# A change to a kernel

A Trainium2 kernel in raw Bass. Each change is traced through the code before it is run; then its result is given, and at the end why.

## The inputs

From the reference program:

~~~python
kernel_name = 'mk_adj_preln_d2_adj_r2_510ff8'
_drawn_inputs = setup_inputs
def setup_inputs(seed: int=0):
    np.random.seed(seed)
    _w = jnp.asarray
    def _rec_inputs():
        import jax
        import jax.numpy as jnp
        _gk = jax.random.key(seed)
        x = -0.000929 + 1 * jax.random.normal(jax.random.fold_in(_gk, 1), (4096, 128), jnp.float32)
        _a = jax.random.bernoulli(jax.random.fold_in(_gk, 2), 0.00390625, (4096, 4096))
        _a = jnp.logical_or(_a, jnp.eye(4096, dtype=bool))
        _af = _a.astype(jnp.float32)
        _af = _af * jax.random.uniform(jax.random.fold_in(_gk, 3), (4096, 4096), jnp.float32, 0.05, 1)
        adj = _af
        return (x, adj)
    x, adj = _rec_inputs()
    def _L0_gnn_setup():
        import jax, jax.numpy as jnp
        import numpy as np
        N = 4096
        H = 128
        key = jax.random.key(seed)
        k_x, k_A, k_W = jax.random.split(key, 3)
        x = jax.random.normal(k_x, (N, H), dtype=jnp.float32)
        A = jax.random.uniform(k_A, (N, N), dtype=jnp.float32)
        alpha = jnp.array([0.5], dtype=jnp.float32)
        bound = 1.0 / np.sqrt(H)
        W = jax.random.uniform(k_W, (H, H), dtype=jnp.float32, minval=-bound, maxval=bound)
        b = jnp.zeros((H,), dtype=jnp.float32)
        t = jnp.zeros((1,), dtype=jnp.float32)
        return {'t': t, 'x': x, 'A': A, 'alpha': alpha, 'W': W, 'b': b}
    _L0_gnn_all = _L0_gnn_setup()
    _L0_gnn_in = {k: v for k, v in _L0_gnn_all.items() if k in ('t', 'alpha', 'W', 'b')}
    del _L0_gnn_all
    def _L1_gnn_setup():
        import jax, jax.numpy as jnp
        import numpy as np
        def _lap_mul(A, x):
            d = 1.0 / jnp.sqrt(jnp.sum(A, axis=-1))
            return d[:, None] * (A @ (d[:, None] * x))
        key = jax.random.key(seed)
        k1, k2, k3, k4, k5, k6 = jax.random.split(key, 6)
        N, D_IN, D_OUT = (2048, 128, 128)
        x = jax.random.normal(k1, (N, D_IN), dtype=jnp.float32)
        A = jax.random.uniform(k2, (N, N), dtype=jnp.float32)
        s1 = 1.0 / np.sqrt(D_IN)
        W1 = jax.random.uniform(k3, (D_IN, D_OUT), minval=-s1, maxval=s1, dtype=jnp.float32)
        b1 = jax.random.uniform(k4, (D_OUT,), minval=-s1, maxval=s1, dtype=jnp.float32)
        W2 = jax.random.uniform(k5, (D_IN, D_OUT), minval=-s1, maxval=s1, dtype=jnp.float32)
        b2 = jax.random.uniform(k6, (D_OUT,), minval=-s1, maxval=s1, dtype=jnp.float32)
        return {'x': x, 'A': A, 'W1': W1, 'b1': b1, 'W2': W2, 'b2': b2, 'sigma': 1, 'k': 4}
    _L1_gnn_all = _L1_gnn_setup()
    _L1_gnn_in = {k: v for k, v in _L1_gnn_all.items() if k in ('W1', 'b1', 'W2', 'b2')}
    del _L1_gnn_all
    return {'x': x, 'adj': adj, 'L0_gnn_t': _L0_gnn_in['t'], 'L0_gnn_alpha': _L0_gnn_in['alpha'], 'L0_gnn_W': _L0_gnn_in['W'], 'L0_gnn_b': _L0_gnn_in['b'], 'L1_gnn_W1': _L1_gnn_in['W1'], 'L1_gnn_b1': _L1_gnn_in['b1'], 'L1_gnn_W2': _L1_gnn_in['W2'], 'L1_gnn_b2': _L1_gnn_in['b2']}
def setup_inputs(seed=0):
    import zlib
    import numpy as np
    out = dict(_drawn_inputs(seed))
    spreads = {'L0_gnn_b': (0.0, 0.1)}
    factors = {'L1_gnn_b1': 2.767}
    for name, (base, spread) in spreads.items():
        noise = np.random.default_rng([zlib.crc32(name.encode()), seed]).standard_normal(out[name].shape)
        drawn = base * np.exp(spread * noise) if base else spread * noise
        out[name] = jnp.asarray(drawn.astype(out[name].dtype))
    for name, factor in factors.items():
        out[name] = (out[name] * factor).astype(out[name].dtype)
    return out
~~~

## The kernel

This version passes the check below. Parts that the changes do not touch are left out, as marked.

~~~python
from contextlib import ExitStack
import concourse.bass as bass
from concourse import mybir
F32 = mybir.dt.float32
F32R = mybir.dt.float32r
U32 = mybir.dt.uint32
ALU = mybir.AluOpType
ACT = mybir.ActivationFunctionType
AX = mybir.AxisListType
P = 128
CHUNK = 512
K = CHUNK // P
SLOTS = 4
NEAR = 4
# ... lines 15 to 17 left out
LEAK = 0.1
DMA = 16
def graph_layers(nc, x_d, at_d, alpha_d, wt_d, b_d, w1_d, b1_d, w2_d, b2_d, ident_d, out_d, u_d):
    N, H = x_d.shape
    TILES = N // P
    CHUNKS = N // CHUNK
    GROUPS = TILES // K
    LAPS = GROUPS // SLOTS
    SWEEP = CHUNKS * GROUPS
    PAIRS = CHUNKS // 2
    assert H == P and CHUNKS % 2 == 0 and GROUPS == LAPS * SLOTS and PAIRS * 2 == 8
    x_tiles = x_d.rearrange("(t p) f -> p t f", p=P)
    out_tiles = out_d.rearrange("(t p) f -> p t f", p=P)
    u_tiles = u_d.rearrange("(t p) f -> p t f", p=P)
    with ExitStack() as ctx:
        def sb(name, shape, dt=F32):
            return ctx.enter_context(nc.sbuf_tensor(name, shape, dt))
        def sem(name):
# ... lines 36 to 45 stand in the diff
        b_row = sb("b_row", [P, P])
        b1_row = sb("b1_row", [P, P])
# ... lines 48 to 57 left out
        d_col = sb("d_col", [P, TILES])
        d2_col = sb("d2_col", [P, TILES])
# ... lines 60 to 63 left out
        pow_out = sb("pow_out", [P, 2, K])
# ... lines 65 to 68 left out
        prod_t = sb("prod_t", [P, CHUNK])
        deg_part = sb("deg_part", [P, CHUNK])
        work = sb("work", [P, K, P])
# ... lines 72 to 77 stand in the diff
        top8 = sb("top8", [P, K, TOP])
        idx8 = sb("idx8", [P, K, TOP], U32)
        dist_in = sb("dist_in", [P, K, NEAR])
        dist = sb("dist", [P, K, NEAR])
        sim_sum = sb("sim_sum", [P, K])
# ... lines 83 to 105 stand in the diff
        ps_q = psum[:, BANK_Q, :]
        x_in = sem("x_in")
        small_in = [sem(f"small_in{i}") for i in range(8)]
# ... lines 109 to 114 stand in the diff
        rstd_ready = sem("rstd_ready")
        h_norm = sem("h_norm")
# ... lines 117 to 131 stand in the diff
        zt_split = sem("zt_split")
        z_done = sem("z_done")
        q_psum = sem("q_psum")
        q_split = sem("q_split")
        q_done = sem("q_done")
        z_staged = sem("z_staged")
        pair_ready = sem("pair_ready")
        pair_free = sem("pair_free")
        row_ready = sem("row_ready")
        row_free = sem("row_free")
        dist_wanted = sem("dist_wanted")
        dist_ready = sem("dist_ready")
# ... lines 144 to 149 stand in the diff
        near_ready = sem("near_ready")
        stored = [sem(f"stored{s}") for s in range(2)]
# ... lines 152 to 157 stand in the diff
            return t[:, bass.ds(i, 1)] if not isinstance(i, int) else t[:, i:i + 1]
        def cols(t, c):
            return t[:, bass.ds(c * CHUNK, CHUNK)] if not isinstance(c, int) else t[:, c * CHUNK:(c + 1) * CHUNK]
        def over_features(v):
            return v.unsqueeze(2).to_broadcast([P, K, P])
        def over_tiles(v):
            return v.unsqueeze(1).to_broadcast([P, K, P])
        def wait_apart(eng, what, value):
            eng.wait_ge(what, value)
# ... lines 167 to 195 stand in the diff
                pe.wait_ge(h_ready, g + 1)
                if g >= 2:
                    pe.wait_ge(ht_ready, g - 1)
                for k in range(K):
                    last = nc.tensor.transpose(psum[:, BANK_T + g % 2, k * P:(k + 1) * P], feat_a[:, g * K + k, :], ident[:, :])
                last.then_inc(ht_psum, 1)
            def stream(sweep, c, par, feat, between):
                first = isinstance(c, int) and c == 0
# ... lines 204 to 219 stand in the diff
            def weights(n, rhs):
                pe.wait_ge(w_used, n + 1)
                for k in range(K):
                    last = nc.tensor.matmul(ps_w[:, k, :], prod_t[:, k * P:(k + 1) * P], rhs[:, :], start=True, stop=True)
                return last
            def finish1(c, g):
                if g == 1:
                    pe.wait_ge(y1_ready, c + 1)
                    weights(c, wt)
                    for k in range(K):
# ... lines 230 to 236 stand in the diff
                    pe.wait_ge(z_ready, c + 1)
                    pe.wait_ge(z_done, c + 1)
                    for k in range(K):
                        last = nc.tensor.transpose(ps_t[:, k * P:(k + 1) * P], norm[:, k, :], ident[:, :])
                    last.then_inc(zt_psum, 1)
                if g == 5:
# ... lines 243 to 276 stand in the diff
                        pe.wait_ge(pair_free, (i * K + k) * PAIRS + (q + 1))
                        parts = ((pick[:, :], z_norm), (z_hi_now[:, k, :], z_hi), (z_hi_now[:, k, :], z_lo),
# ... lines 279 to 291 stand in the diff
                                          (b_row, b_d), (b1_row, b1_d), (b2_row, b2_d))):
                act.dma_start(to[:, :], of).then_inc(small_in[i], DMA)
            free_at_first(act, h1_ready, sq_ready)
            for par in range(2):
                act.sem_inc(stored[par], DMA)
            def h_of(g):
                act.wait_ge(h_norm, g + 1)
                nc.scalar.activation(feat_a[:, g * K:(g + 1) * K, :], h1[:, g * K:(g + 1) * K, :], ACT.Relu).then_inc(h_ready, 1)
            def ht_of(g):
                act.wait_ge(ht_psum, g + 1)
                nc.scalar.activation(cols(h_t, g), psum[:, BANK_T + g % 2, :], ACT.Copy, scale=beta[:, 0:1]).then_inc(ht_ready, 1)
            for g in range(GROUPS):
                h_of(g)
# ... lines 305 to 340 stand in the diff
            def rows_of(i, before):
                for k in range(K):
                    act.wait_ge(row_free, i * K + (k + 1))
                    for half_row in range(2):
# ... lines 345 to 351 stand in the diff
                        last = nc.scalar.activation(part, part, ACT.Copy, scale=-1.0)
                    last.then_inc(row_ready, 1)
                    if k == 1 and before:
                        similarities(i - 1, False)
            rows_of(0, False)
# ... lines 357 to 373 stand in the diff
            dve.drain()
            for t in range(TILES):
                nc.vector.bn_aggr(mean_var[:, t, :], stats[:, t, :])
            dve.drain()
            nc.vector.tensor_scalar(var_eps[:, :], mean_var[:, :, 1], LN_EPS, None, ALU.add).then_inc(var_ready, 1)
            dve.wait_ge(small_in[0], DMA)
            nc.vector.tensor_scalar(beta[:, :], alpha[:, :], -1.0, 1.0, ALU.mult, ALU.add)
            dve.wait_ge(rstd_ready, 1)
            for t in range(TILES):
                last = nc.vector.tensor_scalar(h1[:, t, :], x_sb[:, t, :], mean_var[:, t, 0:1], rstd0[:, t:t + 1],
                                               ALU.subtract, ALU.mult)
                if t % K == K - 1:
                    last.then_inc(h_norm, 1)
            def row_sums(c, g):
                dve.drain()
# ... lines 389 to 404 left out
            def finish1_a(c):
                dve.wait_ge(w_ready, c + 1)
                nc.vector.tensor_copy(tiles(deg, c), ps_deg)
                nc.vector.tensor_copy(pow_in[:, 1, :], ps_deg)
                nc.vector.tensor_scalar(out_deg[:, :], ps_deg, alpha[:, 0:1], beta[:, 0:1], ALU.mult, ALU.add)
                dve.drain()
                nc.vector.tensor_scalar(deg_zero[:, :], out_deg[:, :], 0.0, None, ALU.is_equal)
                dve.drain()
                nc.vector.tensor_tensor(deg_safe[:, :], out_deg[:, :], deg_zero[:, :], ALU.add)
                dve.drain()
                nc.vector.reciprocal(inv_deg[:, :], deg_safe[:, :])
                nc.vector.tensor_scalar(deg_zero[:, :], deg_zero[:, :], -1.0, 1.0, ALU.mult, ALU.add)
                dve.drain()
                nc.vector.tensor_tensor(inv_deg[:, :], inv_deg[:, :], deg_zero[:, :], ALU.mult)
                dve.drain()
                nc.vector.tensor_tensor(work[:, :, :], ps_w, over_features(inv_deg[:, :]), ALU.mult).then_inc(w_used, 1)
                dve.drain()
                nc.vector.tensor_tensor(work[:, :, :], work[:, :, :], over_tiles(b_row[:, :]), ALU.add)
                dve.drain()
                nc.vector.scalar_tensor_tensor(out=tiles(x_sb, c), in0=work[:, :, :], scalar=0.0, in1=tiles(x_sb, c),
                                               op0=ALU.max, op1=ALU.add)
                dve.drain()
                for k in range(K):
                    nc.vector.bn_stats(stats[:, k, :], tile_at(x_sb, c * K + k)[:, 0])
                dve.drain()
                for k in range(K):
                    nc.vector.bn_aggr(mean_var[:, k, :], stats[:, k, :])
                dve.drain()
                dve.wait_ge(h1_ready, c + 1)
                nc.vector.tensor_scalar(pow_in[:, 0, :], mean_var[:, 0:K, 1], LN_EPS, None, ALU.add).then_inc(pow_wanted, 1)
            def finish1_b(c):
                dve.wait_ge(pow_ready, c + 1)
                for k in range(K):
# ... lines 438 to 443 stand in the diff
                    mix(before, par)
                for g in range(GROUPS):
                    row_sums(c, g)
                    if before is not None and g == 1:
# ... lines 448 to 453 stand in the diff
            with dve.Fori(0, CHUNKS // 2 - 1) as i:
                sums_of(i * 2 + 1, i * 2, 0)
# ... lines 456 to 482 stand in the diff
                for k in range(K):
                    wait_apart(dve, row_ready, i * K + (k + 1))
                    nc.vector.max(top8[:, k, :], rows[:, k % 2, :])
                    dve.drain()
                    nc.vector.max_index(idx8[:, k, :], top8[:, k, :], rows[:, k % 2, :]).then_inc(row_free, 1)
                    if k == 2 and before:
                        degrees(i - 1)
                dve.drain()
                nc.vector.tensor_copy(tiles(near, i), idx8[:, :, 0:NEAR])
                nc.vector.tensor_scalar(dist_in[:, :, :], top8[:, :, 0:NEAR], -1.0, SIM_EPS, ALU.mult, ALU.add).then_inc(dist_wanted, 1)
            def degrees(i):
                dve.wait_ge(sim_ready, i + 1)
                nc.vector.tensor_reduce(sim_sum[:, :], tiles(sim, i), AX.X, ALU.add)
                dve.drain()
                nc.vector.tensor_tensor(sim_deg[:, :], sim_sum[:, :], tiles(deg, i), ALU.add).then_inc(deg2_wanted, 1)
            search(0, False)
            with dve.Fori(1, GROUPS) as i:
                search(i, True)
# ... lines 501 to 509 stand in the diff
                        row = gathered[:, par, k * NEAR + j, :]
                        if j == 0:
                            last = nc.vector.tensor_scalar(near_sum[:, k, :], row, s, None, ALU.mult)
                        else:
                            last = nc.vector.scalar_tensor_tensor(out=near_sum[:, k, :], in0=row, scalar=s, in1=near_sum[:, k, :],
                                                                  op0=ALU.mult, op1=ALU.add)
# ... lines 516 to 547 stand in the diff
            nc.gpsimd.memset(pick[P // 2:P // 2 + 1, :].bitcast(F32), 1.0)
            pool.drain()
# ... lines 550 to 552 left out
            with pool.Fori(0, CHUNKS) as c:
                pool.wait_ge(pow_wanted, c + 1)
                nc.gpsimd.tensor_tensor(pow_out[:, :, :], pow_in[:, :, :],
                                        neg_half[:, 0:2 * K].rearrange("p (a k) -> p a k", a=2), ALU.pow).then_inc(pow_ready, 1)
            def stage(i, k):
# ... lines 558 to 582 stand in the diff
                    wait_apart(pool, idx_ready, i * 2 + (par + 1))
                    for m in range(K * NEAR):
                        nc.gpsimd.indirect_dma_start(
                            out=gathered[:, par, m, :], out_offset=None, in_=u_d,
                            in_offset=bass.IndirectOffsetOnAxis(ap=idx_now[:, par, m:m + 1], axis=0)).then_inc(rows_in[par], DMA)
# ... lines 588 to 612 left out
~~~

## The check

Each version is built for the chip and then run in the instruction-level simulator with its race detector on. The run must end, and the outputs must be finite and agree with the reference within bounds. A version can fail by a data race, a semaphore race, a deadlock, NaN or inf, wrong values, a read of memory that it has not written, or a refusal by the build. The simulator fills memory that was never written with NaN and refuses most reads of bytes that still belong to an earlier tile.

## Change 1, to the kernel above

~~~diff
--- before.py
+++ after.py
@@ -36,10 +36,10 @@
             return ctx.enter_context(nc.semaphore(name))
         x_sb = sb("x_sb", [P, TILES, P])
         h1 = sb("h1", [P, TILES, P])
-        feat_a = sb("feat_a", [P, TILES, P])
         ring = sb("ring", [P, SLOTS, K, CHUNK])
         ident = sb("ident", [P, P])
         ones = sb("ones", [P, P])
+        zeros = sb("zeros", [P, CHUNK])
         wt = sb("wt", [P, P])
         w1 = sb("w1", [P, P])
         w2 = sb("w2", [P, P])
@@ -72,6 +72,7 @@
         norm = sb("norm", [P, K, P])
         square = sb("square", [P, K, P])
         z_sq_t = sb("z_sq_t", [P, CHUNK])
+        feat_now = sb("feat_now", [P, K, P])
         z_hi_now = sb("z_hi_now", [P, K, P], F32R)
         z_lo_now = sb("z_lo_now", [P, K, P], F32R)
         pick = sb("pick", [P, P], F32R)
@@ -83,23 +84,29 @@
         sim_deg = sb("sim_deg", [P, K])
         idx_now = sb("idx_now", [P, 2, K * NEAR], U32)
         KB = 1024
-        arena = sb("arena", [P, 80 * KB // 4])
-        arena_at = nc.sbuf_base - 80 * KB
+        arena = sb("arena", [P, 112 * KB // 4])
+        arena_at = nc.sbuf_base - 112 * KB
         def region(name, offset, shape, dt=F32):
-            return nc.alloc_sbuf_tensor_at(name, shape, dt, offset=arena_at + offset)
-        feat_b = region("feat_b", 0, [P, TILES, P])
-        h_t = region("h_t", 16 * KB, [P, N])
+            return nc.alloc_sbuf_tensor_at(name, shape, dt, offset=arena_at + offset * KB)
+        h_t = region("h_t", 32, [P, N])
+        acc = region("acc", 48, [P, K, CHUNK])
+        feat_a = region("feat_a", 64, [P, TILES, P])
+        feat_b = [region(f"feat_b_{x}", o, [P, TILES, P], F32R) for x, o in (("hi", 0), ("lo", 16))]
+        a_parts2 = [region(f"a2_{x}", o, [P, 2, K, CHUNK], F32R) for x, o in (("hi", 80), ("lo", 96))]
+        z_hi = region("z_hi", 32, [P, N], F32R)
+        z_lo = region("z_lo", 48, [P, N], F32R)
+        z_norm = region("z_norm", 64, [P, N], F32R)
         rows = region("rows", 0, [P, 2, N])
-        z_hi = region("z_hi", 32 * KB, [P, N], F32R)
-        z_lo = region("z_lo", 48 * KB, [P, N], F32R)
-        acc = region("acc", 64 * KB, [P, K, CHUNK])
-        z_norm = region("z_norm", 64 * KB, [P, N], F32R)
-        gathered = region("gathered", 32 * KB, [P, 2, K * NEAR, P])
-        near_sum = region("near_sum", 48 * KB, [P, K, P])
-        x1_b2 = region("x1_b2", 50 * KB, [P, K, P])
-        out_sb = region("out_sb", 52 * KB, [P, 2, K, P])
+        feat_c = [region(f"feat_c_{x}", o, [P, TILES, P], F32R) for x, o in (("hi", 80), ("lo", 96))]
+        a_parts3 = [region(f"a3_{x}", o, [P, 2, K, CHUNK], F32R) for x, o in (("hi", 0), ("lo", 16))]
+        gathered = region("gathered", 32, [P, 2, K * NEAR, P])
+        y_all = region("y_all", 48, [P, N])
+        near_sum = region("near_sum", 64, [P, K, P])
+        x1_b2 = region("x1_b2", 66, [P, K, P])
+        out_sb = region("out_sb", 68, [P, 2, K, P])
         psum = ctx.enter_context(nc.psum_tensor("psum", [P, 8, CHUNK], F32))
         BANK_W, BANK_DEG, BANK_T, BANK_Q = 2, 3, 4, 5
+        BANK_PAIRS = 4
         ps_w = psum[:, BANK_W, :].rearrange("p (k f) -> p k f", k=K)
         ps_deg = psum[:, BANK_DEG, 0:K]
         ps_t = psum[:, BANK_T, :]
@@ -109,6 +116,9 @@
         load_done = [sem(f"load_done{s}") for s in range(SLOTS)]
         pe_groups = sem("pe_groups")
         dve_groups = sem("dve_groups")
+        hi_ready = sem("hi_ready")
+        tile_in = [sem(f"tile_in{k}") for k in range(K)]
+        tile_used = sem("tile_used")
         unread = sem("unread")
         consts = sem("consts")
         var_ready = sem("var_ready")
@@ -117,15 +127,18 @@
         h_ready = sem("h_ready")
         ht_psum = sem("ht_psum")
         ht_ready = sem("ht_ready")
-        prod_ready = sem("prod_ready")
         y1_ready = sem("y1_ready")
         y_ready = sem("y_ready")
+        y_kept = sem("y_kept")
+        near_psum = sem("near_psum")
+        y3_ready = sem("y3_ready")
         w_ready = sem("w_ready")
         w_used = sem("w_used")
         pow_wanted = sem("pow_wanted")
         pow_ready = sem("pow_ready")
         norm_ready = sem("norm_ready")
         h1_ready = sem("h1_ready")
+        feat_b_ready = sem("feat_b_ready")
         z_ready = sem("z_ready")
         sq_ready = sem("sq_ready")
         zt_psum = sem("zt_psum")
@@ -144,6 +157,7 @@
         sim_ready = sem("sim_ready")
         deg2_wanted = sem("deg2_wanted")
         feat_ready = sem("feat_ready")
+        feat_c_ready = sem("feat_c_ready")
         u_stored = sem("u_stored")
         idx_ready = sem("idx_ready")
         rows_in = [sem(f"rows_in{s}") for s in range(2)]
@@ -152,6 +166,8 @@
         def free_at_first(eng, *whats):
             for what in whats:
                 eng.sem_inc(what, 1)
+        EARLY = 2
+        at_tiles = at_d.rearrange("c g p (k n) -> g k p c n", k=K)
         def tiles(t, c):
             return t[:, bass.ds(c * K, K)] if not isinstance(c, int) else t[:, c * K:(c + 1) * K]
         def tile_at(t, i):
@@ -167,29 +183,50 @@
             eng.sem_inc(unread, 1)
         def tiles_of(d, c):
             return tiles(d, c)
+        def early_tile(k):
+            return ring[:, SLOTS // 2 + k // 2, (k % 2) * EARLY:(k % 2 + 1) * EARLY, :]
+        def arrived(eng, sweep, c, g):
+            before = sweep * CHUNKS * LAPS - (EARLY * LAPS if sweep == 2 else 0)
+            eng.wait_ge(load_done[g % SLOTS], (c * LAPS + (g // SLOTS + 1 + before)) * DMA)
+        def split_count(sweep, c, g):
+            return c * GROUPS + (g + 1 + ((sweep - 1) * SWEEP - (EARLY * GROUPS if sweep == 2 else 0)))
         block = ctx.enter_context(nc.Block())
         @block.sync
         def _(sp):
             for g in range(GROUPS):
                 sp.dma_start(x_sb[:, g * K:(g + 1) * K, :], x_tiles[:, g * K:(g + 1) * K, :]).then_inc(x_in, DMA)
             def load(sweep, c, g):
-                n = c * GROUPS + g + sweep * SWEEP
-                if sweep or not isinstance(c, int) or n >= SLOTS:
+                n = c * GROUPS + g + (sweep * SWEEP - (EARLY * GROUPS if sweep == 2 else 0))
+                if sweep == 0 and (not isinstance(n, int) or n >= SLOTS):
                     sp.wait_ge(pe_groups, n - SLOTS + 1)
-                    if sweep == 0:
-                        sp.wait_ge(dve_groups, n - SLOTS + 1)
-                    elif sweep == 1 and isinstance(c, int):
-                        sp.wait_ge(dve_groups, min(SWEEP, n - SLOTS + 1))
+                if sweep == 1 and isinstance(n, int) and n - SLOTS < SWEEP:
+                    sp.wait_ge(pe_groups, n - SLOTS + 1)
+                if not isinstance(n, int) or n >= SLOTS:
+                    sp.wait_ge(dve_groups, n - SLOTS + 1)
                 sp.dma_start(ring[:, g % SLOTS].rearrange("p k n -> p (k n)"),
                              at_d[c, g]).then_inc(load_done[g % SLOTS], DMA)
-            for sweep in range(3):
+            for sweep in range(2):
                 for g in range(GROUPS):
                     load(sweep, 0, g)
                 with sp.Fori(1, CHUNKS) as c:
                     for g in range(GROUPS):
                         load(sweep, c, g)
-        def arrived(eng, sweep, c, g):
-            eng.wait_ge(load_done[g % SLOTS], (c * LAPS + g // SLOTS + 1 + sweep * CHUNKS * LAPS) * DMA)
+            def load_tiles(i, first):
+                for k in range(K):
+                    if not first:
+                        sp.wait_ge(tile_used, i * K + k + 1 - K)
+                    sp.dma_start(early_tile(k), at_tiles[i, k][:, 0:EARLY, :]).then_inc(tile_in[k], DMA)
+            sp.wait_ge(dve_groups, 2 * SWEEP)
+            load_tiles(0, True)
+            with sp.Fori(1, GROUPS) as i:
+                load_tiles(i, False)
+            for g in range(GROUPS):
+                if g % SLOTS == SLOTS // 2 and g < SLOTS:
+                    sp.wait_ge(tile_used, TILES)
+                load(2, EARLY, g)
+            with sp.Fori(EARLY + 1, CHUNKS) as c:
+                for g in range(GROUPS):
+                    load(2, c, g)
         @block.tensor
         def _(pe):
             def transposes(g):
@@ -204,16 +241,31 @@
                 for g in range(GROUPS):
                     if sweep == 0 and first:
                         transposes(g)
-                    if sweep == 1 and first:
-                        pe.wait_ge(h1_ready, g + 2)
-                    if sweep == 2 and first:
-                        pe.wait_ge(feat_ready, g + 1)
                     arrived(pe, sweep, c, g)
                     for k in range(K):
                         t = g * K + k
                         last = nc.tensor.matmul(psum[:, par, :], feat[:, t, :], ring[:, g % SLOTS, k, :],
-                                                start=(t == 0), stop=(t == TILES - 1 and sweep < 2),
-                                                skip_group_check=(sweep == 2))
+                                                start=(t == 0), stop=(t == TILES - 1))
+                    last.then_inc(pe_groups, 1)
+                    if between is not None:
+                        between(g)
+            def stream_parts(sweep, c, par, feat, a_parts, between):
+                for g in range(GROUPS):
+                    if sweep == 1 and isinstance(c, int) and c == 0:
+                        pe.wait_ge(feat_b_ready, g + 2)
+                    if sweep == 2 and g == 0:
+                        pe.wait_ge(y_kept, c - 1)
+                    if sweep == 2 and isinstance(c, int) and c == EARLY:
+                        pe.wait_ge(feat_c_ready, g + 1)
+                    pe.wait_ge(hi_ready, split_count(sweep, c, g))
+                    for k in range(K):
+                        for m in range(2):
+                            nc.tensor.matmul(psum[:, par, :], feat[m][:, g * K + k, :], a_parts[0][:, g % 2, k, :],
+                                             start=(g == k == m == 0), stop=False)
+                    pe.wait_ge(dve_groups, split_count(sweep, c, g) + SWEEP)
+                    for k in range(K):
+                        last = nc.tensor.matmul(psum[:, par, :], feat[0][:, g * K + k, :], a_parts[1][:, g % 2, k, :],
+                                                start=False, stop=(g == GROUPS - 1 and k == K - 1))
                     last.then_inc(pe_groups, 1)
                     if between is not None:
                         between(g)
@@ -230,7 +282,7 @@
                         last = nc.tensor.matmul(ps_deg[:, k:k + 1], deg_part[:, k * P:(k + 1) * P], ones[:, 0:1], start=True, stop=True)
                     last.then_inc(w_ready, 1)
             def finish2(c, g):
-                if g == 1:
+                if g == 0:
                     pe.wait_ge(y_ready, c + 1)
                     weights(c + CHUNKS, w1).then_inc(w_ready, 1)
                 if g == 3:
@@ -243,34 +295,44 @@
                     pe.wait_ge(zt_split, c + 1)
                     pe.wait_ge(q_done, c + 1)
                     nc.tensor.matmul(ps_q, ones[:, :], z_sq_t[:, :], start=True, stop=True).then_inc(q_psum, 1)
-            def finish3(c, par, g):
-                if g == 4:
+            def finish3(c, g):
+                if g == 5:
                     pe.wait_ge(near_ready, c + 1)
-                    for k in range(K):
-                        last = nc.tensor.matmul(psum[:, par, k * P:(k + 1) * P], near_sum[:, k, :], ident[:, :],
-                                                start=False, stop=(k == K - 1), skip_group_check=True)
-                    last.then_inc(prod_ready, 1)
-                if g == 6:
-                    pe.wait_ge(y_ready, c + CHUNKS + 1)
+                    pe.wait_ge(y3_ready, c + 1)
+                    for k in range(K):
+                        last = nc.tensor.transpose(ps_t[:, k * P:(k + 1) * P], near_sum[:, k, :], ident[:, :])
+                    last.then_inc(near_psum, 1)
+                if g == 7:
+                    pe.wait_ge(y3_ready, c + 2)
                     weights(c + 2 * CHUNKS, w2).then_inc(w_ready, 1)
-            def run_sweep(sweep, feat, before, finish):
-                stream(sweep, 0, 0, feat, before)
-                with pe.Fori(0, CHUNKS // 2 - 1) as i:
-                    stream(sweep, i * 2 + 1, 1, feat, lambda g: finish(i * 2, 0, g))
-                    stream(sweep, i * 2 + 2, 0, feat, lambda g: finish(i * 2 + 1, 1, g))
-                stream(sweep, CHUNKS - 1, 1, feat, lambda g: finish(CHUNKS - 2, 0, g))
-            free_at_first(pe, zt_psum, q_psum, prod_ready)
+            free_at_first(pe, zt_psum, q_psum, near_psum)
+            def run_sweep(first, stream, before, finish):
+                stream(first, 0, before)
+                with pe.Fori(0, (CHUNKS - first) // 2 - 1) as i:
+                    for j in range(1, 3):
+                        stream(i * 2 + (first + j), j % 2, lambda g, c=i * 2 + (first + j), j=j: finish(c, g))
+                stream(CHUNKS - 1, 1, lambda g: finish(CHUNKS - 1, g))
             for i in range(1, 8):
                 pe.wait_ge(small_in[i], DMA)
             pe.wait_ge(consts, 1)
-            run_sweep(0, feat_a, None, lambda c, par, g: finish1(c, g))
-            run_sweep(1, feat_b, lambda g: finish1(CHUNKS - 1, g), lambda c, par, g: finish2(c, g))
+            run_sweep(0, lambda c, par, b: stream(0, c, par, feat_a, b), None, lambda c, g: finish1(c - 1, g))
+            run_sweep(0, lambda c, par, b: stream_parts(1, c, par, feat_b, a_parts2, b),
+                      lambda g: finish1(CHUNKS - 1, g), lambda c, g: finish2(c - 1, g))
             for g in range(GROUPS):
                 finish2(CHUNKS - 1, g)
             pe.wait_ge(z_done, CHUNKS + 1)
             pe.wait_ge(q_done, CHUNKS + 1)
             pe.wait_ge(w_used, 2 * CHUNKS + 1)
-            with pe.Fori(0, GROUPS) as i:
+            for b in range(EARLY):
+                nc.tensor.matmul(psum[:, b, :], zeros[:, 0:P], zeros[:, :], start=True, stop=False, skip_group_check=True)
+            def early(i, k):
+                pe.wait_ge(feat_ready, i + 1)
+                pe.wait_ge(tile_in[k], (i + 1) * DMA)
+                for b in range(EARLY):
+                    last = nc.tensor.matmul(psum[:, b, :], feat_now[:, k, :], early_tile(k)[:, b, :],
+                                            start=False, stop=False, skip_group_check=True)
+                last.then_inc(tile_used, 1)
+            def distances(i, lag):
                 for k in range(K):
                     pe.wait_ge(z_staged, i * K + (k + 1))
                     for q in range(PAIRS):
@@ -279,13 +341,25 @@
                                  (z_lo_now[:, k, :], z_hi))
                         for m, (lhs, rhs) in enumerate(parts):
                             for b in range(2):
-                                last = nc.tensor.matmul(psum[:, 2 * q + b, :], lhs, cols(rhs, 2 * q + b),
+                                last = nc.tensor.matmul(psum[:, BANK_PAIRS + 2 * (q % 2) + b, :], lhs, cols(rhs, 2 * q + b),
                                                         start=(m == 0), stop=(m == len(parts) - 1))
                         last.then_inc(pair_ready, 1)
-            pe.wait_ge(pair_free, (TILES + 1) * PAIRS)
-            run_sweep(2, feat_a, None, finish3)
-            for g in range(GROUPS):
-                finish3(CHUNKS - 1, 1, g)
+                    if lag:
+                        early(i - 2, k)
+            for i in range(2):
+                distances(i, False)
+            with pe.Fori(2, GROUPS) as i:
+                distances(i, True)
+            for i in range(GROUPS - 2, GROUPS):
+                for k in range(K):
+                    early(i, k)
+            pe.wait_ge(pair_free, TILES * PAIRS + 2)
+            pe.wait_ge(y_kept, EARLY)
+            run_sweep(EARLY, lambda c, par, b: stream_parts(2, c, par, feat_c, a_parts3, b),
+                      lambda g: finish3(0, g), lambda c, g: finish3(c - 2, g))
+            for c in range(CHUNKS - 2, CHUNKS):
+                for g in range(GROUPS):
+                    finish3(c, g)
         @block.scalar
         def _(act):
             for i, (to, of) in enumerate(((alpha, alpha_d), (ident, ident_d), (wt, wt_d), (w1, w1_d), (w2, w2_d),
@@ -305,36 +379,58 @@
                 if g >= 1:
                     ht_of(g - 1)
             ht_of(GROUPS - 1)
-            with act.Fori(0, CHUNKS) as c:
+            def features(c):
                 act.wait_ge(norm_ready, c + 1)
                 nc.scalar.activation(tiles(h1, c), norm[:, :, :], ACT.Relu)
                 nc.scalar.activation(tiles(d_col, c), pow_out[:, 1, :], ACT.Copy)
-                for k in range(K):
-                    last = nc.scalar.activation(tile_at(feat_b, c * K + k)[:, 0], norm[:, k, :], ACT.Relu, scale=pow_out[:, 1, k:k + 1])
-                last.then_inc(h1_ready, 1)
-            def product(sweep, c, par, done, value):
-                act.wait_ge(done, value)
-                act.wait_ge(w_ready, c + sweep * CHUNKS)
-                nc.scalar.activation(prod_t[:, :], psum[:, par, :], ACT.Copy).then_inc(y_ready, 1)
-            with act.Fori(0, CHUNKS // 2) as i:
-                for par in range(2):
-                    c = i * 2 + par
-                    product(1, c, par, pe_groups, c * GROUPS + SWEEP + GROUPS)
+                act.wait_ge(feat_b_ready, c + 1)
+                for k in range(K):
+                    nc.scalar.activation(feat_now[:, k, :], norm[:, k, :], ACT.Relu, scale=pow_out[:, 1, k:k + 1])
+                act.drain()
+                nc.scalar.activation(tiles(feat_b[0], c), feat_now[:, :, :], ACT.Copy).then_inc(h1_ready, 1)
+            with act.Fori(0, CHUNKS - 1) as c:
+                features(c)
+            def upper(sweep, c, g, a_parts):
+                act.wait_ge(pe_groups, split_count(sweep, c, g) + (SWEEP - 2))
+                arrived(act, sweep, c, g)
+                nc.scalar.activation(a_parts[0][:, g % 2], ring[:, g % SLOTS], ACT.Copy).then_inc(hi_ready, 1)
+            def finish2(c, par, g):
+                if g == 1:
+                    act.wait_ge(pe_groups, c * GROUPS + (SWEEP + GROUPS))
+                    act.wait_ge(w_ready, c + CHUNKS)
+                    nc.scalar.activation(prod_t[:, :], psum[:, par, :], ACT.Copy).then_inc(y_ready, 1)
+                if g == 4:
                     act.drain()
                     wait_apart(act, z_ready, c + 1)
                     for k in range(K):
                         last = nc.scalar.activation(square[:, k, :], norm[:, k, :], ACT.Square,
                                                     accum_out=tile_at(sq_col, c * K + k))
                     last.then_inc(sq_ready, 1)
+                if g == 5:
                     act.wait_ge(zt_psum, c + 2)
                     act.wait_ge(q_psum, c + 1)
                     nc.scalar.activation(cols(z_hi, c), ps_t, ACT.Copy)
                     nc.scalar.activation(z_sq_t[:, :], ps_t, ACT.Square).then_inc(zt_split, 1)
+                if g == 7:
                     act.wait_ge(q_psum, c + 2)
                     nc.scalar.activation(cols(z_norm, c), ps_q, ACT.Copy, scale=-0.5).then_inc(q_split, 1)
+            def chunk2(c, before, par):
+                for g in range(GROUPS):
+                    upper(1, c, g, a_parts2)
+                    if before is not None:
+                        finish2(before, par, g)
+                    elif g == 4:
+                        features(CHUNKS - 1)
+            chunk2(0, None, None)
+            with act.Fori(0, CHUNKS // 2 - 1) as i:
+                chunk2(i * 2 + 1, i * 2, 0)
+                chunk2(i * 2 + 2, i * 2 + 1, 1)
+            chunk2(CHUNKS - 1, CHUNKS - 2, 0)
+            for g in range(GROUPS):
+                finish2(CHUNKS - 1, 1, g)
             act.wait_ge(q_done, CHUNKS + 1)
             act.drain()
-            act.sem_inc(pair_free, PAIRS)
+            act.sem_inc(pair_free, 2)
             def similarities(i, last):
                 act.wait_ge(dist_ready, i + 1)
                 nc.scalar.activation(tiles(sim, i), dist[:, :, :], ACT.Exp, scale=-0.5).then_inc(sim_ready, 1)
@@ -345,7 +441,7 @@
                         for q in range(half_row * PAIRS // 2, (half_row + 1) * PAIRS // 2):
                             wait_apart(act, pair_ready, (i * K + k) * PAIRS + (q + 1))
                             nc.scalar.activation(rows[:, k % 2, q * 2 * CHUNK:(q + 1) * 2 * CHUNK],
-                                                 psum[:, 2 * q:2 * q + 2, :].rearrange("p b n -> p (b n)"),
+                                                 psum[:, BANK_PAIRS + 2 * (q % 2):BANK_PAIRS + 2 * (q % 2) + 2, :].rearrange("p b n -> p (b n)"),
                                                  ACT.Relu, scale=-2.0, bias=tile_at(sq_col, i * K + k)).then_inc(pair_free, 1)
                         act.drain()
                         part = rows[:, k % 2, half_row * N // 2:(half_row + 1) * N // 2]
@@ -357,17 +453,37 @@
             with act.Fori(1, GROUPS) as i:
                 rows_of(i, True)
             similarities(GROUPS - 1, True)
-            with act.Fori(0, CHUNKS // 2) as i:
-                for par in range(2):
-                    c = i * 2 + par
-                    product(2, c, par, prod_ready, c + 2)
-                    act.wait_ge(w_used, c + 2 * CHUNKS + 2)
-                    act.dma_start(tiles_of(out_tiles, c), out_sb[:, par]).then_inc(stored[par], DMA)
-            for par in range(2):
-                act.wait_ge(stored[par], (CHUNKS // 2 + 1) * DMA)
+            def keep(c, par):
+                nc.scalar.activation(cols(y_all, c), psum[:, par, :], ACT.Copy).then_inc(y_kept, 1)
+            def chunk3(c, before, store, slot):
+                for g in range(GROUPS):
+                    upper(2, c, g, a_parts3)
+                    if g == 1 and before is not None:
+                        act.wait_ge(pe_groups, split_count(2, c, g) + (SWEEP - 2))
+                        keep(c - 1, before)
+                    if g == 3 and store is not None:
+                        store_out(store, slot)
+            def store_out(c, slot):
+                act.wait_ge(w_used, c + (2 * CHUNKS + 2))
+                act.dma_start(tiles_of(out_tiles, c), out_sb[:, slot]).then_inc(stored[slot], DMA)
+            act.wait_ge(tile_used, TILES)
+            act.wait_ge(row_free, TILES + 2)
+            for b in range(EARLY):
+                keep(b, b)
+            chunk3(EARLY, None, None, None)
+            chunk3(EARLY + 1, 0, 0, 0)
+            with act.Fori(EARLY // 2 + 1, CHUNKS // 2) as i:
+                chunk3(i * 2, 1, i * 2 - 3, 1)
+                chunk3(i * 2 + 1, 0, i * 2 - 2, 0)
+            act.wait_ge(pe_groups, split_count(2, CHUNKS - 1, GROUPS - 1) + SWEEP)
+            keep(CHUNKS - 1, 1)
+            for c in range(CHUNKS - 3, CHUNKS):
+                store_out(c, c % 2)
+            for slot in range(2):
+                act.wait_ge(stored[slot], (CHUNKS // 2 + 1) * DMA)
         @block.vector
         def _(dve):
-            free_at_first(dve, w_used, z_done, q_done)
+            free_at_first(dve, w_used, z_done, q_done, y3_ready, feat_b_ready)
             dve.wait_ge(x_in, GROUPS * DMA)
             for t in range(TILES):
                 nc.vector.bn_stats(stats[:, t, :], x_sb[:, t, :])
@@ -438,6 +554,10 @@
                     last = nc.vector.tensor_scalar(norm[:, k, :], tile_at(x_sb, c * K + k)[:, 0], mean_var[:, k, 0:1],
                                                    pow_out[:, 0, k:k + 1], ALU.subtract, ALU.mult)
                 last.then_inc(norm_ready, 1)
+            def finish1_c(c):
+                dve.wait_ge(h1_ready, c + 2)
+                nc.vector.tensor_tensor(tiles(feat_b[1], c), feat_now[:, :, :], tiles(feat_b[0], c).bitcast(F32),
+                                        ALU.subtract).then_inc(feat_b_ready, 1)
             dve.wait_ge(small_in[5], DMA)
             def sums_of(c, before, par=None):
                 if before is not None:
@@ -448,6 +568,8 @@
                         finish1_a(before)
                     if before is not None and g == 2:
                         finish1_b(before)
+                    if before is not None and g == 4:
+                        finish1_c(before)
                 fold_sums()
             sums_of(0, None)
             dve.wait_ge(ht_ready, GROUPS)
@@ -456,27 +578,49 @@
                 sums_of(i * 2 + 2, i * 2 + 1, 1)
             sums_of(CHUNKS - 1, CHUNKS - 2, 0)
             mix(CHUNKS - 1, 1)
-            finish1_a(CHUNKS - 1)
-            finish1_b(CHUNKS - 1)
+            def lower(sweep, c, g, a_parts):
+                dve.wait_ge(hi_ready, split_count(sweep, c, g))
+                nc.vector.tensor_tensor(a_parts[1][:, g % 2], ring[:, g % SLOTS], a_parts[0][:, g % 2].bitcast(F32),
+                                        ALU.subtract).then_inc(dve_groups, 1)
+            def finish2(c, g):
+                if g == 2:
+                    dve.drain()
+                    dve.wait_ge(w_ready, c + (CHUNKS + 1))
+                    for k in range(K):
+                        last = nc.vector.scalar_tensor_tensor(out=work[:, k, :], in0=ps_w[:, k, :], scalar=tile_at(d_col, c * K + k),
+                                                              in1=b1_row[:, :], op0=ALU.mult, op1=ALU.add)
+                    last.then_inc(w_used, 1)
+                    dve.drain()
+                    dve.wait_ge(h1_ready, CHUNKS + 1)
+                    dve.wait_ge(zt_psum, c + 1)
+                    dve.wait_ge(sq_ready, c + 1)
+                    nc.vector.scalar_tensor_tensor(out=norm[:, :, :], in0=work[:, :, :], scalar=LEAK, in1=work[:, :, :],
+                                                   op0=ALU.mult, op1=ALU.max).then_inc(z_ready, 1)
+                if g == 6:
+                    dve.wait_ge(zt_split, c + 1)
+                    nc.vector.tensor_tensor(cols(z_lo, c), ps_t, cols(z_hi, c).bitcast(F32), ALU.subtract).then_inc(z_done, 1)
+                if g == 7:
+                    dve.wait_ge(q_split, c + 1)
+                    low = cols(z_norm, c)[P // 2:P]
+                    nc.vector.scalar_tensor_tensor(out=low, in0=ps_q[P // 2:P], scalar=-0.5, in1=low.bitcast(F32),
+                                                   op0=ALU.mult, op1=ALU.subtract).then_inc(q_done, 1)
+            def chunk2(c, before):
+                for g in range(GROUPS):
+                    lower(1, c, g, a_parts2)
+                    if before is not None:
+                        finish2(before, g)
+                    elif g == 1:
+                        finish1_a(CHUNKS - 1)
+                    elif g == 2:
+                        finish1_b(CHUNKS - 1)
+                    elif g == 5:
+                        finish1_c(CHUNKS - 1)
             dve.wait_ge(small_in[6], DMA)
-            with dve.Fori(0, CHUNKS) as c:
-                dve.wait_ge(w_ready, c + CHUNKS + 1)
-                for k in range(K):
-                    last = nc.vector.scalar_tensor_tensor(out=work[:, k, :], in0=ps_w[:, k, :], scalar=tile_at(d_col, c * K + k),
-                                                          in1=b1_row[:, :], op0=ALU.mult, op1=ALU.add)
-                last.then_inc(w_used, 1)
-                dve.drain()
-                dve.wait_ge(h1_ready, CHUNKS + 1)
-                dve.wait_ge(zt_psum, c + 1)
-                dve.wait_ge(sq_ready, c + 1)
-                nc.vector.scalar_tensor_tensor(out=norm[:, :, :], in0=work[:, :, :], scalar=LEAK, in1=work[:, :, :],
-                                               op0=ALU.mult, op1=ALU.max).then_inc(z_ready, 1)
-                dve.wait_ge(zt_split, c + 1)
-                nc.vector.tensor_tensor(cols(z_lo, c), ps_t, cols(z_hi, c).bitcast(F32), ALU.subtract).then_inc(z_done, 1)
-                dve.wait_ge(q_split, c + 1)
-                lower = cols(z_norm, c)[P // 2:P]
-                nc.vector.scalar_tensor_tensor(out=lower, in0=ps_q[P // 2:P], scalar=-0.5, in1=lower.bitcast(F32),
-                                               op0=ALU.mult, op1=ALU.subtract).then_inc(q_done, 1)
+            chunk2(0, None)
+            with dve.Fori(1, CHUNKS) as c:
+                chunk2(c, c - 1)
+            for g in range(GROUPS):
+                finish2(CHUNKS - 1, g)
             dve.sem_inc(row_free, 2)
             def search(i, before):
                 dve.drain()
@@ -501,9 +645,9 @@
             degrees(GROUPS - 1)
             def lay_indices(c, par):
                 nc.vector.tensor_copy(idx_now[:, par, :].rearrange("p (k j) -> p k j", k=K), tiles(near, c)).then_inc(idx_ready, 1)
-            def near_sums(i, c, par):
-                dve.wait_ge(rows_in[par], (i + 1) * (K * NEAR * DMA))
-                dve.wait_ge(prod_ready, c + 1)
+            def near_sums(c, par, uses):
+                dve.wait_ge(rows_in[par], uses * (K * NEAR * DMA))
+                dve.wait_ge(near_psum, c + 1)
                 for j in range(NEAR):
                     for k in range(K):
                         s = tile_at(sim, c * K + k)[:, 0, j:j + 1]
@@ -516,32 +660,51 @@
                     if j < NEAR - 1:
                         dve.drain()
                 last.then_inc(near_ready, 1)
+            def product(c):
+                dve.wait_ge(y_kept, c + 1)
+                dve.wait_ge(w_ready, c + 2 * CHUNKS)
+                dve.wait_ge(near_psum, c + 2)
+                nc.vector.tensor_tensor(prod_t[:, :], ps_t, cols(y_all, c), ALU.add).then_inc(y3_ready, 1)
+            def outputs(c, par, uses):
+                dve.drain()
                 nc.vector.tensor_tensor(x1_b2[:, :, :], tiles(x_sb, c), over_tiles(b2_row[:, :]), ALU.add)
-            def outputs(i, c, par):
-                dve.drain()
-                dve.wait_ge(w_ready, c + 2 * CHUNKS + 1)
-                dve.wait_ge(stored[par], (i + 1) * DMA)
+                dve.drain()
+                dve.wait_ge(w_ready, c + (2 * CHUNKS + 1))
+                dve.wait_ge(stored[par], uses * DMA)
                 for k in range(K):
                     last = nc.vector.scalar_tensor_tensor(out=out_sb[:, par, k, :], in0=ps_w[:, k, :], scalar=tile_at(d2_col, c * K + k),
                                                           in1=x1_b2[:, k, :], op0=ALU.mult, op1=ALU.add)
                 last.then_inc(w_used, 1)
+            def chunk3(c, par, uses, out, out_uses):
+                for g in range(GROUPS):
+                    lower(2, c, g, a_parts3)
+                    if g == 1 and out is not None:
+                        outputs(out, 1 - par, out_uses)
+                    if g == 4:
+                        near_sums(c - EARLY, par, uses)
+                        lay_indices(c, par)
+                    if g == 6:
+                        product(c - EARLY)
             dve.wait_ge(small_in[7], DMA)
             dve.drain()
             for par in range(2):
                 lay_indices(par, par)
-            with dve.Fori(0, CHUNKS // 2 - 1) as i:
-                for par in range(2):
-                    near_sums(i, i * 2 + par, par)
-                    lay_indices(i * 2 + (par + 2), par)
-                    outputs(i, i * 2 + par, par)
-            for par in range(2):
-                near_sums(CHUNKS // 2 - 1, CHUNKS - 2 + par, par)
-                outputs(CHUNKS // 2 - 1, CHUNKS - 2 + par, par)
+            chunk3(EARLY, 0, 1, None, None)
+            chunk3(EARLY + 1, 1, 1, 0, 1)
+            with dve.Fori(EARLY // 2 + 1, CHUNKS // 2) as i:
+                chunk3(i * 2, 0, i, i * 2 - 3, i - 1)
+                chunk3(i * 2 + 1, 1, i, i * 2 - 2, i)
+            outputs(CHUNKS - 3, 1, CHUNKS // 2 - 1)
+            for c in range(CHUNKS - 2, CHUNKS):
+                near_sums(c, c % 2, CHUNKS // 2)
+                product(c)
+                outputs(c, c % 2, CHUNKS // 2)
         @block.gpsimd
         def _(pool):
             nc.gpsimd.memset(neg_half[:, :], -0.5)
             nc.gpsimd.memset(half[:, :, :], 0.5)
             nc.gpsimd.memset(pick[:, :].bitcast(F32), 0.0)
+            nc.gpsimd.memset(zeros[:, :], 0.0)
             pool.drain()
             nc.gpsimd.memset(pick[0:1, :].bitcast(F32), 1.0)
             pool.drain()
@@ -558,25 +721,41 @@
                 at = (bass.ds((i * K + k) * P, P) if not isinstance(i, int) else slice((i * K + k) * P, (i * K + k + 1) * P))
                 nc.gpsimd.tensor_copy(z_hi_now[:, k, :], z_hi[:, at].bitcast(F32))
                 nc.gpsimd.tensor_copy(z_lo_now[:, k, :], z_lo[:, at].bitcast(F32)).then_inc(z_staged, 1)
-            def scaled(i):
+            def roots(i):
                 pool.wait_ge(dist_wanted, i + 1)
                 nc.gpsimd.tensor_tensor(dist[:, :, :], dist_in[:, :, :], half[:, :, :], ALU.pow).then_inc(dist_ready, 1)
+            def scaled(i, first):
                 pool.wait_ge(deg2_wanted, i + 1)
                 nc.gpsimd.tensor_tensor(tiles(d2_col, i), sim_deg[:, :], neg_half[:, 0:K], ALU.pow)
                 pool.drain()
-                nc.gpsimd.tensor_tensor(tiles(feat_a, i), tiles(h1, i), tiles(d2_col, i).unsqueeze(2).to_broadcast([P, K, P]),
+                if not first:
+                    pool.wait_ge(tile_used, i * K)
+                    pool.wait_ge(u_stored, i * DMA)
+                nc.gpsimd.tensor_tensor(feat_now[:, :, :], tiles(h1, i), over_features(tiles(d2_col, i)),
                                         ALU.mult).then_inc(feat_ready, 1)
-                pool.wait_ge(feat_ready, i + 1)
-                pool.dma_start(tiles_of(u_tiles, i), tiles(feat_a, i)).then_inc(u_stored, DMA)
+                pool.drain()
+                pool.dma_start(tiles_of(u_tiles, i), feat_now[:, :, :]).then_inc(u_stored, DMA)
+                nc.gpsimd.tensor_copy(tiles(feat_c[0], i), feat_now[:, :, :])
+                pool.drain()
+                nc.gpsimd.tensor_tensor(tiles(feat_c[1], i), feat_now[:, :, :], tiles(feat_c[0], i).bitcast(F32),
+                                        ALU.subtract).then_inc(feat_c_ready, 1)
+            def step(i, before):
+                for k in range(K):
+                    pool.wait_ge(pair_ready, (i * K + k + 1) * PAIRS)
+                    stage(i + 1, k)
+                if before:
+                    scaled(i - 1, before == "first")
+                roots(i)
             pool.wait_ge(z_done, CHUNKS + 1)
             for k in range(K):
                 stage(0, k)
-            with pool.Fori(0, GROUPS - 1) as i:
-                for k in range(K):
-                    pool.wait_ge(pair_ready, (i * K + k + 1) * PAIRS)
-                    stage(i + 1, k)
-                scaled(i)
-            scaled(GROUPS - 1)
+            step(0, None)
+            step(1, "first")
+            with pool.Fori(2, GROUPS - 1) as i:
+                step(i, "later")
+            scaled(GROUPS - 2, False)
+            roots(GROUPS - 1)
+            scaled(GROUPS - 1, False)
             pool.wait_ge(u_stored, GROUPS * DMA)
             with pool.Fori(0, CHUNKS // 2) as i:
                 for par in range(2):
~~~

### Trace

**1. The diff in order.**
- Allocations: `feat_a` moves into the arena; `zeros` and `feat_now` are added; the arena grows from 80 to 112 KiB, with new aliases (`feat_b`, `a_parts2`, `feat_c`, `a_parts3`, `y_all`).
- PSUM: pairs move to banks 4–7, leaving 0–1 for early sums.
- Semaphores: adds `hi_ready`, `tile_in`, `tile_used`, `y_kept`, `near_psum`, `y3_ready`, `feat_b_ready`, `feat_c_ready`; drops `prod_ready`.
- Sync: sweep 2 loads single tiles for chunks 0–1, then chunks 2–7.
- Tensor: `stream_parts`, `early`, new `finish3`.
- Scalar: `features`, `upper`, `finish2`, `keep`, `chunk3`.
- Vector: `finish1_c`, `lower`, `product`, `chunk3`.
- Pool: `roots`, `scaled`, `step`.

Constants: TILES 32, GROUPS 8, LAPS 2, SWEEP 64, PAIRS 4.

**2. Does SBUF hold it?** `x_sb`, `h1` and `ring` take 65536 bytes, the arena 114688, eight [P,P] constants 4096, `zeros` 2048, nine 2 KiB buffers 18432, `pick` 512: 205312. Printed small tensors bring about 206200. The Trainium skill's SBUF page gives about 208 KiB usable, 212992 bytes, so some 6.8 KB remain. The left-out declarations, by their visible uses (`stats` 768, `near` and `sim` 512 each, columns of 128), come to roughly 3 KB. The full total cannot be formed, but no printed line exceeds the space.

**3. Do live aliases collide?** Regions in KiB: `feat_b` 0–32, `h_t` 32–48, `acc` 48–56, `feat_a` 64–80, `a_parts2` 80–112.
- `z_hi` over `h_t` is written after `z_ready`, which DVE raises after its last `mix`.
- `z_norm` over `feat_a` follows `pe_groups` at least 72.
- `rows` over `feat_b` follows `pair_ready`, after sweep 1.
- `a_parts3` over `rows` follows `act.wait_ge(row_free, TILES + 2)`, that is 34 = 2 + 32.
- `feat_c` over `a_parts2` follows the pool's `z_done` wait.
- `y_all`, `gathered` and `near_sum` follow all the distance matmuls.

The aliases are ordered.

**4. Ring counts.** Sweep 1, chunk 0, g=0: n=64, waiting for `pe_groups` and `dve_groups` 61. At g=4 it waits for `dve_groups` 65; `lower` waits for `hi_ready`, so ACT's read is covered too. In sweep 2, `sp.wait_ge(dve_groups, 2 * SWEEP)` precedes the tiles in slots 2–3. Tile i=1,k=0 waits for `tile_used` 1, i=7,k=3 for 28. Chunk 2 has n=128+g: g=0 waits for 125, g=2 for `tile_used` 32, g=4 for 129. `arrived(2,2,0)` gives 4+1+28=33, the 33rd load of slot 0. The counts agree.

**5. Can `a_parts` be overwritten under PE?** Sweep 1 group s waits for `pe_groups` s+62, so group s−2 is finished. `lower` inherits this through `hi_ready`. PE takes the high half at `hi_ready` s and the low half at `dve_groups` s+64. Sweep 2 starts at s=16+1+48=65 and ends at 112; `pe_groups` ends at 64+64+48=176, equal to ACT's final wait of 112+64. Two slots suffice.

**6. Does the sweep 0 to 1 turn deadlock?** DVE runs `lower` 0 and 1, then `finish1_a(7)` waits for `w_ready` 8. PE gets there after group 1, needing `feat_b_ready` 3 and `dve_groups` 66, both available. ACT runs `features(7)` after its fifth `upper`; DVE's `finish1_b(7)` at g=2 feeds it. At g=5 DVE waits for `h1_ready` 9 and raises `feat_b_ready` to 9, which PE group 7 needs. `features(c+1)` waits for `feat_b_ready` c+2, so `feat_now` is not overwritten while `finish1_c(c)` reads it. No cycle here.

**7. Sweep 1, middle trip.** In chunk c+1, ACT at g=1 has `pe_groups` through chunk c and copies `prod_t`; PE's `between(0)` consumes it; DVE at g=2 reads `ps_w`; PE transposes after group 3; ACT reads `ps_t` at g=5; PE makes `ps_q` after group 5; DVE takes `z_lo` at g=6; ACT and then DVE finish `z_norm` at g=7. Each `upper(g)` needs only PE group g−2, already issued ahead of each hook. Bank c%2 is reused only after PE waited for `y_ready` c+1. That holds.

**8. Pair banks.** Pair n waits for `pair_free` n+1; the initial 2 means pair n−2 was read, matching two bank pairs. The first use of banks 4–5 follows the `z_done` and `q_done` waits of 9. The final wait is 130. ACT reads 4–7 while early matmuls write 0–1, so the bank collision in the PSUM page cannot occur.

**9. Early sums.** The zero matmul covers 128 partitions by 512 columns with `start=True`, then `start=False` adds where the bits are set, as the PSUM page says. `early_tile(k)[:, b, :]` holds chunk b of source tile 4i+k, and `feat_now[:, k, :]` the same tile, so the product matches the old sweep. No other start touches banks 0–1 until `y_kept` 2. `zeros` is set before the pool drain; the line raising `consts` is left out.

**10. Does the lagged loop lock?** `early(0,0)` follows `distances(2,0)` and needs `scaled(0)` in `step(1)`, needing `degrees(0)`, inside `search(1)` at k=2, whose rows come from `distances(1)`, already issued. `similarities(0)` uses `roots(0)` from `step(0)`. In a middle `step(4)`, `scaled(3)` waits for `tile_used` 12, supplied by `early(2,3)` at the end of `distances(4)`, needing only `scaled(2)` of `step(3)`. At the end, `scaled(6)` needs 24 from `early(5)`, `scaled(7)` needs 28 from `early(6)`, before which `roots(7)` has run. `u_stored` i*16 guards the outgoing DMA. There is no cycle.

**11. Operands.** Pool reads only SBUF. The added `product` and `lower` take at most one PSUM input. F32R matmuls pair F32R with F32R, the plain ones F32 with F32. High/high, low/high and high/low give the split product, written by rounding engines as `z_hi` already was.

**12. Sweep 3.** Chunk 2 does `near_sums(0)` at g=4, PE's transpose after group 5, `product(0)` at g=6, weights after group 7 at `w_used` 17. Chunk 3 g=1 runs `outputs(0)` at `w_ready` 17; ACT stores at g=3 after `w_used` 18. Chunk 5 runs `outputs(2,0)` at `stored[0]` 32, after store 0. In the tail, `outputs(5,1)` waits for 48 (stores 1, 3), `outputs(6,0)` for 64 (0, 2, 4), `outputs(7,1)` for 64, supplied by store 5. `near_sums` uses run 1, 2, 3, 4 per slot; indices follow the gather's completion. `near_sum` is held by `near_psum` c+1 and `ps_t` by `y3_ready` c+1.

**13. Weighing.** No failure follows from a printed line. Residual risks are the tight SBUF total with its left-out part, builder treatment of the early group that never sets `stop`, and close neighbours shifted by split rounding. The riskiest access is pool's overwrite of `feat_now`, closed by `pool.wait_ge(tile_used, i * K)` with the `u_stored` wait. The forecast is a pass.

Verdict before the run: it passes the check (chance of passing: 78 in 100).

### Result

The version passed the check.

## Why change 1 passed

A near version deadlocked:

~~~text
DeadlockException: Deadlock detected!
simulate(): machine quiescent with 33 timeline(s) still parked — deadlock:
  core 0 I-188: parked on SemWait { wait: SyncWait { sync_type: semaphore, id: 114, ant_name: Some("dve_groups"), wait_mode: sem_ge_imm, wait_value: Some(65), wait_reg: None }, receive_overhead_ns: 0 }
  core 0 I-3780: parked on SemWait { wait: SyncWait { sync_type: semaphore, id: 134, ant_name: Some("w_ready"), wait_mode: sem_ge_imm, wait_value: Some(8), wait_reg: None }, receive_overhead_ns: 7 }
[cut]
~~~

From that version to this one:

~~~diff
--- before.py
+++ after.py
@@ -380,5 +380,5 @@
                     ht_of(g - 1)
             ht_of(GROUPS - 1)
-            with act.Fori(0, CHUNKS) as c:
+            def features(c):
                 act.wait_ge(norm_ready, c + 1)
                 nc.scalar.activation(tiles(h1, c), norm[:, :, :], ACT.Relu)
@@ -389,4 +389,6 @@
                 act.drain()
                 nc.scalar.activation(tiles(feat_b[0], c), feat_now[:, :, :], ACT.Copy).then_inc(h1_ready, 1)
+            with act.Fori(0, CHUNKS - 1) as c:
+                features(c)
             def upper(sweep, c, g, a_parts):
                 act.wait_ge(pe_groups, split_count(sweep, c, g) + (SWEEP - 2))
@@ -418,4 +420,6 @@
                     if before is not None:
                         finish2(before, par, g)
+                    elif g == 4:
+                        features(CHUNKS - 1)
             chunk2(0, None, None)
             with act.Fori(0, CHUNKS // 2 - 1) as i:
@@ -575,7 +579,4 @@
             sums_of(CHUNKS - 1, CHUNKS - 2, 0)
             mix(CHUNKS - 1, 1)
-            finish1_a(CHUNKS - 1)
-            finish1_b(CHUNKS - 1)
-            finish1_c(CHUNKS - 1)
             def lower(sweep, c, g, a_parts):
                 dve.wait_ge(hi_ready, split_count(sweep, c, g))
@@ -609,4 +610,10 @@
                     if before is not None:
                         finish2(before, g)
+                    elif g == 1:
+                        finish1_a(CHUNKS - 1)
+                    elif g == 2:
+                        finish1_b(CHUNKS - 1)
+                    elif g == 5:
+                        finish1_c(CHUNKS - 1)
             dve.wait_ge(small_in[6], DMA)
             chunk2(0, None)
~~~

The easiest place to break is the turn from sweep 0 to sweep 1. Chunk 7's finish needs PE's hook after group 1 of sweep 1, and that group needs split parts that DVE and ACT make.

In the near version DVE ran `finish1_a(CHUNKS - 1)` before any `lower`, parked on `w_ready` 8, which fits I-3780. ACT's `Fori(0, CHUNKS)` ended on `norm_ready` 8, due only from `finish1_b(7)`, so no `upper` ran and `hi_ready` stayed 0. PE's group 0 waits for `hi_ready` 1, so its hook never raised `w_ready` to 8. The wait for `dve_groups` 65 (I-188) is likely SP's load of g=4: 68 - 4 + 1 = 65.

The passing version does `lower` for groups 0 and 1 before `elif g == 1: finish1_a(CHUNKS - 1)`, and stops ACT's early loop at `CHUNKS - 1`. ACT's `features(CHUNKS - 1)` follows `upper` 4, and `finish1_c` follows `lower` 5. PE group 7 then finds `feat_b_ready` 9 (1 + 8). The rule, from the code: an in-order engine must not wait for work that needs its own later instructions. The message shows the parked waits; the cycle is read from the code.

On a chip. No chip run of this version is shown, and a pass in the simulator leaves that open.

The trace in hindsight. The forecast was right. Step 6 decided it: it found `lower` 0 and 1 ahead of the wait for `w_ready` 8, and `features(7)` after the fifth `upper`, the order whose absence deadlocked the near version. Step 2 rested on left-out declarations for its estimate of 3 KB, and step 9 left the line raising `consts` open. The pass settles step 13's doubts for the simulator and the build: the space fits, the early group without `stop` is accepted, and the split rounding stays within bounds.

To carry over. When a change makes one sweep's matmuls depend on operands that other engines prepare, recheck the tail work of the previous sweep: each engine's wait for that tail must come after the preparation that lets the matmul engine reach it.
